# A change to a kernel

A Trainium2 kernel in raw Bass. Each change is traced through the code before it is run; then its result is given, and at the end why.

## The inputs

From the reference program:

~~~python
kernel_name = 'mk_macaron_d1_jaxref_r4_7e7b45'
_drawn_inputs = setup_inputs
def setup_inputs(seed: int=0):
    np.random.seed(seed)
    _w = jnp.asarray
    def _L0_attn_setup():
        import jax, jax.numpy as jnp
        import numpy as np
        DT = 0.01
        DAMP_MIN = 0.0005
        BATCH, SEQ, D_IN, N_STATE = (16, 512, 256, 128)
        key = jax.random.key(seed)
        k1, k2, k3, k4, k5 = jax.random.split(key, 5)
        u = jax.random.normal(k1, (BATCH, SEQ, D_IN), jnp.float32)
        A_real = jnp.minimum(jax.random.normal(k2, (N_STATE,), jnp.float32) * 0.1 - DAMP_MIN, -DAMP_MIN)
        A_imag = jax.random.normal(k3, (N_STATE,), jnp.float32)
        B = jax.random.normal(k4, (N_STATE, D_IN), jnp.float32) * 0.02
        C = jax.random.normal(k5, (D_IN, N_STATE), jnp.float32) * 0.02
        return {'u': u, 'A_real': A_real, 'A_imag': A_imag, 'B': B, 'C': C}
    _L0_attn_in = _L0_attn_setup()
    def _L0_ffn_setup():
        import jax, jax.numpy as jnp
        import numpy as np
        B, S, D, E, F = (2, 512, 256, 8, 1024)
        key = jax.random.key(seed)
        ks = jax.random.split(key, 4)
        return {'hidden_states': jax.random.normal(ks[0], (B, S, D), dtype=jnp.float32), 'Wr': jax.random.normal(ks[1], (D, E), dtype=jnp.float32) * (1.0 / np.sqrt(D)), 'W1': jax.random.normal(ks[2], (E, D, F), dtype=jnp.float32) * (1.0 / np.sqrt(D)), 'b1': jnp.zeros((E, F), dtype=jnp.float32), 'W2': jax.random.normal(ks[3], (E, F, D), dtype=jnp.float32) * (1.0 / np.sqrt(F)), 'b2': jnp.zeros((E, D), dtype=jnp.float32)}
    _L0_ffn_in = _L0_ffn_setup()
    _d = {'L0_attn_u': _L0_attn_in['u'], 'L0_attn_A_real': _L0_attn_in['A_real'], 'L0_attn_A_imag': _L0_attn_in['A_imag'], 'L0_attn_B': _L0_attn_in['B'], 'L0_attn_C': _L0_attn_in['C'], 'L0_ffn_Wr': _L0_ffn_in['Wr'], 'L0_ffn_W1': _L0_ffn_in['W1'], 'L0_ffn_b1': _L0_ffn_in['b1'], 'L0_ffn_W2': _L0_ffn_in['W2'], 'L0_ffn_b2': _L0_ffn_in['b2']}
    _x0 = _d['L0_attn_u']
    _d['L0_attn_u'] = jax.random.normal(jax.random.fold_in(jax.random.key(seed), 1), (1, 4096, 256), dtype=_x0.dtype)
    del _x0
    return _d
def setup_inputs(seed=0):
    import zlib
    import numpy as np
    out = dict(_drawn_inputs(seed))
    spreads = {'L0_ffn_b1': (0.0, 0.279), 'L0_ffn_b2': (0.0, 0.1)}
    factors = {}
    for name, (base, spread) in spreads.items():
        noise = np.random.default_rng([zlib.crc32(name.encode()), seed]).standard_normal(out[name].shape)
        drawn = base * np.exp(spread * noise) if base else spread * noise
        out[name] = jnp.asarray(drawn.astype(out[name].dtype))
    for name, factor in factors.items():
        out[name] = (out[name] * factor).astype(out[name].dtype)
    return out
~~~

## The kernel

This version passes the check below. Parts that the changes do not touch are left out, as marked.

~~~python
# ... lines 1 to 3 stand in the diff
F32 = mybir.dt.float32
F16 = mybir.dt.float16
BF16 = mybir.dt.bfloat16
I32 = mybir.dt.int32
U32 = mybir.dt.uint32
U8 = mybir.dt.uint8
ALU = mybir.AluOpType
ACT = mybir.ActivationFunctionType
AX = mybir.AxisListType.X
ABSMAX = bass.bass_isa.ReduceOp.absmax
P = 128
T = 4096
D = 256
DC = D // P
E = 8
F = 1024
FC = F // P
N = 128
NJ = T // P
CH = 512
CT = CH // P
NC = T // CH
NT = NJ + E - 1
NTE = NT + NT % 2
PAIRS = 2
RW = D + 2
NB = E + 1
GR = 8
RING = 6
EPS = 1e-5
DT = 0.01
BIG = 8192.0
# ... lines 36 to 43 left out
NW = 2 * E
class Chain:
    def __init__(self, engine, sem):
        self.engine, self.sem, self.n = engine, sem, 0
    def link(self, instruction):
        instruction.then_inc(self.sem, 1)
        self.n += 1
        self.engine.wait_ge(self.sem, self.n)
def macaron(nc, A):
# ... lines 53 to 55 left out
    x2_dram = nc.dram_tensor("x_after_ssm", [T, D], F32, kind="Internal").ap()
    ctx = ExitStack()
    with ctx:
        def sb(name, shape, dt=F32):
            return ctx.enter_context(nc.sbuf_tensor(name, shape, dt))
        def sem(name):
            return ctx.enter_context(nc.semaphore(name))
        ARENA = 15872
        big = sb("weights_arena", [P, 2 * E * WB + 4 * ARENA], U8)
        iota_r = sb("iota_r", [P, P])
        part = sb("part", [P, 1])
        part_i = sb("part_i", [P, 1], I32)
        iota_i = sb("iota_i", [P, P], I32)
        ident = sb("ident", [P, P])
        earlier = sb("earlier", [P, P], BF16)
        ones = sb("ones", [P, P], BF16)
        one = sb("one", [P, 1])
        rev = sb("rev", [P, E])
        iota_h = sb("iota_h", [P, P], F16)
        token_h = sb("token_h", [P, NJ, PAIRS], F16)
        token_i = sb("token_i", [P, NJ], I32)
        mhalf = sb("mhalf", [P, NJ])
        wr = sb("wr", [P, DC, E])
        wrc = sb("wrc", [P, DC, NB])
        bt = sb("bt", [P, DC, N])
        ct = sb("ct", [P, D + NB])
        b1t = sb("b1t", [P, E * FC])
        ev = sb("ev", [P, 24])
        turn = sb("turn", [P, 2, CH])
        back = sb("back", [P, 2, CH])
        rho = sb("rho", [P, 1])
        state = sb("state", [P, 2])
# ... lines 88 to 98 left out
        logits = sb("logits", [P, NJ, E])
        records = sb("records", [P, NJ, 4])
        shift, rstd, halfp = (records[:, :, k] for k in range(3))
        nmean = sb("nmean", [P, NJ])
        m2 = sb("m2", [P, NJ])
        sorti = sb("sorti", [P, NT, 3], I32)
        eid = sb("eid", [P, NT], I32)
        def view(at, *shape, dt=F32):
            size = 1
            for s in shape:
                size *= s
            words = size // 2 if dt in (F16, BF16) else size
            assert at + words <= ARENA
            a = big[:, 2 * E * WB + 4 * at:2 * E * WB + 4 * (at + words)].bitcast(dt)
            names = "abcd"[:len(shape)]
            if len(shape) == 1:
                return a
            return a.rearrange("p (" + " ".join(names) + ") -> p " + " ".join(names),
                               **{n: s for n, s in zip(names, shape)})
        xall = view(0, NC, CT, D)
        xt = [view(8192 + k * DC * CH, DC, CH) for k in range(2)]
        xstat = view(10240, NJ, 6)
        xmv = view(10432, NJ, 2)
        xve = view(10496, NJ)
        xneg = view(10528, NJ)
        gbc = view(12608, P)
        onesf = view(13120, P)
        dump = view(13312, DC * F, dt=BF16)
        q1 = view(8320, NJ, NTE, dt=F16)
        sval = view(8960, NJ, NTE, dt=F16)
        place_i = view(9600, 2, NJ, dt=I32)
        place_h = view(9664, 2, NJ, PAIRS, dt=F16)
        onerow = view(10240, NJ, P, dt=F16)
        rt = [view(14336 + 256 * k, E * NJ) for k in range(6)]
        hb = [view(k * 1024, FC, P) for k in range(2)]
        b2b = view(2048, E * D)
        hs = [view(4096 + k * 1024, 2, FC, P, dt=F16) for k in range(2)]
        og = [view(6144 + k * RW, RW) for k in range(2)]
        xg = [view(8192 + k * D, D) for k in range(RING)]
        xng = [view(9728 + k * D, D) for k in range(2)]
        xts = [view(10240 + k * 256, 2, DC, P, dt=F16) for k in range(2)]
        xs = view(0, NJ, RW)
        uns = [view(NJ * RW + k * CT * D, CT, D) for k in range(2)]
        uts = [view(NJ * RW + 2 * CT * D + k * DC * CH, DC, CH) for k in range(2)]
        zz = view(NJ * RW + 2 * CT * D + 2 * DC * CH, 2, CH)
        zb = view(NJ * RW + 2 * CT * D + 2 * DC * CH + 2 * CH, 2, CH)
# ... lines 145 to 150 stand in the diff
        rs = sb("rs", [P, NJ])
        nb = sb("nb", [P, NJ])
        sd = sb("sd", [P, NJ])
        lpart = sb("lpart", [P, CT, E])
        junk = sb("junk", [P, D], BF16)
        banks = ctx.enter_context(nc.psum_tensor("banks", [P, 8 * 512], F32))
        bank = [banks[:, 512 * k:512 * (k + 1)] for k in range(8)]
        dumps = [iota_i[:].bitcast(BF16), junk[:], bank[3][:, 0:D], bank[3][:, D:2 * D]]
        ybanks = banks[:, 4 * 512:8 * 512].rearrange("p (i w) -> p i w", i=CT)
        par_in = sem("par_in")
        xload = [sem(f"xload{c}") for c in range(NC)]
        wload = [sem(f"wload{t}") for t in range(NW)]
        iota_done = sem("iota_done")
        const_done = sem("const_done")
        par_t = sem("par_t")
        par_sb = sem("par_sb")
        dve_chain = sem("dve_chain")
        pool_chain = sem("pool_chain")
        rho_in = sem("rho_in")
        rho_out = sem("rho_out")
        ext_t = sem("ext_t")
        a_stats = sem("a_stats")
        a_nb = sem("a_nb")
        a_t = sem("a_t")
        a_xt = sem("a_xt")
        a_lg = sem("a_lg")
        a_ve = sem("a_ve")
        w_sum = sem("w_sum")
        w_sc = sem("w_sc")
# ... lines 180 to 185 stand in the diff
        inv_done = sem("inv_done")
        S = {}
        for ph in (1, 2):
            S[ph] = {k: sem(f"{k}_{ph}") for k in (
                "diff exps top onehot counts rec_ready rec_stored vals row rowused sorted_sb sorted_all b2in xn turned "
                "xt_hi xt m1 gelu h_hi hsplit m2 o_chain o").split()}
# ... lines 192 to 199 stand in the diff
        x1_chunks = x1_dram.rearrange("(n i p) d -> n p i d", p=P, i=CT)
        x2_chunks = x2_dram.rearrange("(n i p) d -> n p i d", p=P, i=CT)
        def in_slot(k):
            return len(range(k, NT, RING))
# ... lines 204 to 211 left out
            a = big[:, (2 * e + which + LAG) * WB:(2 * e + which + LAG + 1) * WB].bitcast(F32)
            return a if which == 0 else a.rearrange("p (f d) -> p f d", f=FC)
        braw = view(14336, D)
        craw = view(14592, DC, N)
# ... lines 216 to 222 stand in the diff
            def load_x(c):
                sp.dma_start(xall[:, c], u_chunks[c]).then_inc(xload[c], 16)
            load_x(0)
            sp.dma_start(wr[:], A["L0_ffn_Wr"].rearrange("(c p) e -> p c e", p=P)).then_inc(par_in, 16)
            sp.dma_start(araw[:, 0:1], A["L0_attn_A_real"].unsqueeze(1)).then_inc(par_in, 16)
            sp.dma_start(araw[:, 1:2], A["L0_attn_A_imag"].unsqueeze(1)).then_inc(par_in, 16)
            sp.dma_start(braw, A["L0_attn_B"]).then_inc(par_in, 16)
            sp.dma_start(craw, A["L0_attn_C"].rearrange("(c p) n -> p c n", p=P)).then_inc(par_in, 16)
            sp.dma_start(b1raw, A["L0_ffn_b1"].rearrange("e (c p) -> (e c) p", p=P)).then_inc(par_in, 16)
            for c in (1, 2):
                load_x(c)
            for e in range(E):
                for c in {1: (3, 4, 5), 2: (6, 7)}.get(e, ()):
                    load_x(c)
                if e >= E - 2:
                    sp.wait_ge(a_t, (e - E + 3) * NC // 2)
                    sp.wait_ge(a_stats, (e - E + 3) * NC // 2)
                for which, W in enumerate((W1, W2)):
                    at = (2 * e + which + LAG) * WB
# ... lines 242 to 252 stand in the diff
                sp.wait_ge(S[ph]["rec_ready"], 1)
                sp.dma_start(rec_dram[ph].rearrange("(p j) k -> p j k", p=P), records[:]).then_inc(S[ph]["rec_stored"], 16)
            store_records(1)
            load_b2(1)
            for k in range(RING):
                sp.wait_ge(S[1]["scat"][k], 16 * in_slot(k))
            for c in range(NC):
# ... lines 260 to 268 stand in the diff
        def _(pool):
            chain = Chain(pool, pool_chain)
            pool.iota(iota_i[:], [[1, P]], base=0, channel_multiplier=0).then_inc(iota_done, 1)
            pool.iota(part_i[:], [[0, 1]], base=0, channel_multiplier=1).then_inc(iota_done, 1)
            pool.memset(mhalf[:], -0.5).then_inc(iota_done, 1)
            pool.wait_ge(iota_done, 3)
            pool.iota(token_i[:], [[P, NJ]], base=-(T // 2), channel_multiplier=1).then_inc(iota_done, 1)
            pool.wait_ge(rho_in, 1)
            pool.tensor_tensor(ev[:, 13:14], ev[:, 12:13], mhalf[:, 0:1], ALU.pow).then_inc(rho_out, 1)
            pool.wait_ge(a_ve, 1)
            chain.link(pool.tensor_tensor(rstd, xve, mhalf[:], ALU.pow))
            pool.tensor_tensor(shift, xneg, rstd, ALU.mult).then_inc(a_nb, 1)
            def ffn(ph, src, dst):
                s = S[ph]
# ... lines 283 to 289 stand in the diff
                        pool.wait_ge(s["o"], q - RING + 1)
                    for to, source, index in ((xg[k], table, 0), (recf[:, k, :], rec_dram[ph], 1)):
                        if index == 1 and q == 0:
                            pool.wait_ge(s["sorted_all"], 1)
                            pool.wait_ge(s["rec_stored"], 16)
                        pool.indirect_dma_start(to, None, source, bass.IndirectOffsetOnAxis(
# ... lines 296 to 302 left out
                    fetch(q)
                for q in range(NT):
                    scatter(q)
# ... lines 306 to 324 stand in the diff
            def turned_x(c):
                act.wait_ge(a_t, c + 1)
                if c >= 2:
                    act.wait_ge(a_lg, c - 1)
                for d in range(DC):
                    last = act.copy(xt[c % 2][:, d, :], bank[2 * (c % 2) + d][:])
                last.then_inc(a_xt, 1)
            def row_sums(e, which):
                act.wait_ge(wload[2 * e + which], 16)
                src = raw(e, which)
                to = dump if which == 0 else dump.rearrange("p (f d) -> p f d", f=FC)
# ... lines 336 to 338 left out
                act.activation(to, src, ACT.Abs, accum_out=wsum[:, n:n + 1]).then_inc(w_sum, 1)
            def high_part(e, which):
                hi, lo = weight_parts(e, which)
                n = 2 * e + which
                act.wait_ge(w_sc, e + 1)
                if e >= 2:
                    act.wait_ge(w_lo, n - LAG + 1)
# ... lines 346 to 352 stand in the diff
            turned_x(2)
            row_sums(0, 1)
            turned_x(3)
# ... lines 356 to 372 left out
                high_part(e, 1)
                if e == 3:
                    odds(1)
# ... lines 376 to 382 stand in the diff
                        act.wait_ge(s["turned"], q - 1)
                    act.wait_ge(s["gath"][q % RING], q // RING * 32 + 32)
                    act.activation(xng[q % 2], xg[q % RING], ACT.Identity, bias=recf[:, q % RING, 0:1],
                                   scale=recf[:, q % RING, 1:2]).then_inc(s["xn"], 1)
                experts = {}
                def high_x(q):
                    e = experts[q] = act.value_load(eid[0:1, q:q + 1], min_val=0, max_val=E - 1)
                    act.wait_ge(s["turned"], q + 1)
                    if q >= 2:
                        act.wait_ge(s["xt"], q - 1)
                        act.wait_ge(s["m1"], q * 2 - 2)
# ... lines 394 to 403 stand in the diff
                        act.wait_ge(s["m1"], q * 2 + half + 1)
                        if half == 0 and q >= 2:
                            act.wait_ge(s["hsplit"], q * 2 - 2)
                        for f in range(half * 4, half * 4 + 4):
                            src = bank[2 * (q % 2) + half][:, (f % 4) * P:(f % 4 + 1) * P]
                            last = act.activation(hb[q % 2][:, f, :], src, ACT.Gelu,
                                                  bias=b1t[:, bass.ds(e * FC + f, 1)], scale=inv1[:, bass.ds(e, 1)])
                        last.then_inc(s["gelu"], 1)
                    if q + 2 < NT:
                        high_x(q + 2)
                    if q + 3 < NT:
                        norm(q + 3)
# ... lines 416 to 422 stand in the diff
                    j = c * CT + i
                    act.activation(uns[c % 2][:, i, :], xs[:, j, 0:D], ACT.Identity, bias=nb[:, j:j + 1],
                                   scale=rs[:, j:j + 1]).then_inc(s_un, 1)
# ... lines 426 to 432 stand in the diff
            def squares(c):
                act.wait_ge(s_x2, c + 1)
                act.wait_ge(s_nm, c + 1)
                if c >= 1:
                    act.wait_ge(s_sq, c)
                for i in range(CT):
                    j = c * CT + i
                    last = act.activation(dumps[i], xs[:, j, 0:D], ACT.Square, bias=nmean[:, j:j + 1],
                                          accum_out=m2[:, j:j + 1])
                last.then_inc(s_sq, 1)
# ... lines 443 to 447 left out
            for c in range(NC):
                if c + 2 < NC:
                    turned(c + 2)
                if c + 3 < NC:
# ... lines 452 to 454 left out
            squares(NC - 1)
# ... lines 456 to 458 left out
        def _(dve):
            chain = Chain(dve, dve_chain)
            link = chain.link
# ... lines 462 to 472 stand in the diff
            link(dve.memset(records[:, :, 3], 0.0))
            dve.tensor_copy(token_h[:, 0:NJ // 2, :], nmean[:, 0:NJ // 2].unsqueeze(2).to_broadcast([P, NJ // 2, PAIRS]))
            dve.tensor_scalar(token_h[:, NJ // 2:NJ, :],
                              nmean[:, NJ // 2:NJ].unsqueeze(2).to_broadcast([P, NJ // 2, PAIRS]), 1.0, None, ALU.add)
            dve.memset(wrc[:, :, E], 1.0 / D)
            def entry_stats(c):
                dve.wait_ge(xload[c], 16)
                for i in range(CT):
                    last = dve.bn_stats(xstat[:, c * CT + i, :], xall[:, c, i, :])
# ... lines 482 to 486 left out
            def weight_scales(e):
# ... lines 488 to 492 left out
                dve.reciprocal(wscale[:, two], wmag[:, two]).then_inc(w_sc, 1)
# ... lines 494 to 501 left out
            for c in range(DC):
                dve.scalar_tensor_tensor(wrc[:, c, 0:E], bank[5][:, E * FC:E * FC + E], -1.0 / D, wr[:, c, :], ALU.mult,
                                         ALU.add).then_inc(par_sb, 1)
# ... lines 505 to 508 left out
            dve.tensor_copy(ct[:, 0:D], bank[4][:, DC * N:DC * N + D]).then_inc(par_sb, 1)
# ... lines 510 to 528 left out
            dve.scalar_tensor_tensor(col(12), col(11), col(11), col(16), ALU.mult, ALU.add).then_inc(rho_in, 1)
# ... lines 530 to 551 left out
            def product_scales():
                of = lambda t, k: t[:, 0:NW].rearrange("p (e k) -> p k e", k=2)[:, k, :]
# ... lines 554 to 565 left out
            ej = lambda a: a.rearrange("p (e j) -> p e j", e=E)
            swap = lambda a: a.rearrange("p (e j) -> p j e", e=E)
            over_e = lambda a: a.unsqueeze(2).to_broadcast([P, NJ, E])
            top = rt[5][:, 0:NJ]
            first = rt[5][:, NJ:2 * NJ]
            pos = rt[5][:, 2 * NJ:3 * NJ]
            tile = rt[5][:, 3 * NJ:4 * NJ]
            small = lambda k: rt[5][:, 5 * NJ + 8 * k:5 * NJ + 8 * k + 8]
            cnt, tiles, tend, base = small(0), small(1), small(2), small(3)
            onehot = rt[3][:, 0:E * NJ // 2].bitcast(BF16)
            def route_choose(ph):
                s = S[ph]
                link(dve.tensor_reduce(top, logits[:], AX, ALU.max))
                link(dve.tensor_tensor(je(rt[2]), logits[:], over_e(top), ALU.is_equal))
                link(dve.tensor_tensor(je(rt[2]), je(rt[2]), rev[:].unsqueeze(1).to_broadcast([P, NJ, E]), ALU.mult))
                link(dve.tensor_reduce(first, je(rt[2]), AX, ALU.max))
                dve.tensor_tensor(je(onehot), rev[:].unsqueeze(1).to_broadcast([P, NJ, E]), over_e(first),
                                  ALU.is_equal).then_inc(s["onehot"], 1)
                dve.tensor_tensor(je(rt[0]), logits[:], over_e(top), ALU.subtract).then_inc(s["top"], 1)
# ... lines 585 to 620 stand in the diff
                                  token_h[:].unsqueeze(2).to_broadcast([P, NJ, NTE // PAIRS, PAIRS]), ALU.mult) \
                    .then_inc(S[ph]["vals"], 1)
            def route_rows(ph, g):
                of = slice(GR * g, GR * g + GR)
                dve.tensor_tensor(
                    onerow[:, of, :].rearrange("p j (k t) -> p j k t", t=PAIRS),
                    iota_h[:].rearrange("p (k t) -> p k t", t=PAIRS).unsqueeze(1).to_broadcast([P, GR, P // PAIRS, PAIRS]),
                    place_h[:, 0, of, :].unsqueeze(2).to_broadcast([P, GR, P // PAIRS, PAIRS]), ALU.is_equal) \
# ... lines 629 to 645 stand in the diff
                number = bank[1][:, 0:NT]
                upper, empty, token, high = (view(12928 + NTE * k, NT) for k in range(4))
                dve.tensor_scalar(empty, number, 0.0, BIG, ALU.is_equal, ALU.mult)
                link(dve.tensor_scalar(upper, number, 0.0, None, ALU.is_gt))
                link(dve.tensor_tensor(token, number, upper, ALU.subtract))
                link(dve.scalar_tensor_tensor(token, token, float(T // 2), empty, ALU.add, ALU.add))
                dve.tensor_scalar(sorti[:, :, 0], token, float(T - 1), None, ALU.min).then_inc(s["sorted_sb"], 1)
                dve.wait_ge(s["sorted_sb"], 1)
                dve.tensor_scalar(sorti[:, :, 1], sorti[:, :, 0], P - 1, 5, ALU.bitwise_and, ALU.arith_shift_left)
                dve.tensor_copy(sorti[:, :, 2], token)
                link(dve.tensor_scalar(high.bitcast(I32), sorti[:, :, 0], 7, None, ALU.arith_shift_right))
# ... lines 657 to 663 stand in the diff
                    src = bank[6 + q % 2][:, 0:DC * P].rearrange("p (c t) -> p c t", c=DC)
                    sc = xscale[:, bass.ds(e, 1)]
                    dve.wait_ge(s["xt_hi"], q + 1)
                    dve.scalar_tensor_tensor(xts[q % 2][:, 1], src, sc, xts[q % 2][:, 0], ALU.mult, ALU.subtract) \
                        .then_inc(s["xt"], 1)
                def split_h(q):
                    sc = hscale[:, bass.ds(experts[q], 1)]
                    if q >= 2:
                        dve.wait_ge(s["m2"], q - 1)
                    for half in range(2):
# ... lines 674 to 678 left out
                        dve.scalar_tensor_tensor(hs[q % 2][:, 1, f, :], hb[q % 2][:, f, :], sc,
                                                 hs[q % 2][:, 0, f, :], ALU.mult, ALU.subtract).then_inc(s["hsplit"], 1)
                def result(q):
# ... lines 682 to 684 left out
                    dve.wait_ge(s["m2"], q + 1)
# ... lines 686 to 724 left out
            dve.tensor_scalar(xve, xmv[:, :, 1], EPS, None, ALU.add).then_inc(a_ve, 1)
# ... lines 726 to 728 left out
            dve.wait_ge(a_lg, NC)
# ... lines 730 to 749 left out
            route_owners(1)
# ... lines 751 to 756 left out
            bounds_up()
            low_part(7, 0)
            product_scales()
# ... lines 760 to 781 stand in the diff
                    scan = dve.tensor_tensor_scan(zz[:, part_of, :], rho[:].to_broadcast([P, CH]), zz[:, part_of, :],
                                                  state[:, part_of:part_of + 1], ALU.mult, ALU.add)
                scan.then_inc(s_scan, 1)
                if c >= 1:
# ... lines 786 to 796 stand in the diff
                dve.tensor_tensor(hr[c % 2], zb[:, 0, :], zb[:, 1, :], ALU.add).then_inc(s_hr, 1)
            logits_of(NC - 1)
            dve.wait_ge(s_lg, NC)
# ... lines 800 to 816 stand in the diff
                pe.transpose(bank[4][:, DC * N + c * P:DC * N + (c + 1) * P], craw[:, c, :], ident[:])
            pe.transpose(bank[5][:, 0:E * FC], b1raw, ident[0:E * FC, 0:E * FC])
            for c in range(DC):
                last = pe.matmul(bank[5][:, E * FC:E * FC + E], onesf, wr[:, c, :], start=(c == 0), stop=(c == DC - 1))
            last.then_inc(par_t, 1)
            def turn_rows(src, to, done):
                for d in range(DC):
# ... lines 824 to 832 stand in the diff
                    pe.wait_ge(a_xt, c - 1)
                turn_rows(xall[:, c], bank[2 * (c % 2):2 * (c % 2) + 2], a_t)
            entry_turn(0)
            for c in range(NC):
                if c + 1 < NC:
                    entry_turn(c + 1)
                if c == 0:
                    pe.wait_ge(par_sb, DC)
                    for d in range(DC):
                        last = pe.matmul(bank[7][:, 0:NB], craw[:, d, :], wrc[:, d, :], start=(d == 0), stop=(d == DC - 1))
# ... lines 843 to 850 left out
            def largest_bounds():
                pe.wait_ge(g_in, 1)
                pe.transpose(bank[7][0:NW + E, 0:P], bound[:], ident[:]).then_inc(g_t, 1)
                pe.wait_ge(g_max, 1)
                pe.matmul(bank[7][:, 256:256 + NW + E], gbc[0:NW + E, :], ident[0:NW + E, 0:NW + E], start=True,
                          stop=True).then_inc(g_all, 1)
            def route(ph):
                s = S[ph]
                onehot = rt[3][:, 0:E * NJ // 2].bitcast(BF16)
                pe.wait_ge(s["onehot"], 1)
                if ph == 1:
                    pe.wait_ge(par_sb, 1 + DC)
                by_expert = onehot.rearrange("p (j e) -> p e j", e=E)
                counted = [bank[0][:, 256 * k:256 * k + 256].rearrange("p (e j) -> p e j", e=E) for k in range(2)]
# ... lines 865 to 871 stand in the diff
                    for j in range(GR * g, GR * g + GR):
# ... lines 873 to 880 stand in the diff
                    pe.wait_ge(s["xn"], q + 1)
                    if q >= 2:
                        pe.wait_ge(s["xt"], q - 1)
                    for d in range(DC):
                        last = pe.transpose(bank[6 + q % 2][:, d * P:(d + 1) * P], xng[q % 2][:, d * P:(d + 1) * P],
                                            ident[:])
                    last.then_inc(s["turned"], 1)
                def weights_of(q):
                    return pe.snap(pe.value_load(eid[0:1, q:q + 1], min_val=0, max_val=E - 1) * (2 * WB))
# ... lines 890 to 908 left out
                def product2(q, w):
# ... lines 910 to 922 left out
                    last.then_inc(s["m2"], 1)
# ... lines 924 to 941 left out
            def turn_chunk(c):
                if c >= 1:
                    pe.wait_ge(s_uts, c)
                for i in range(CT):
                    pe.wait_ge(s_un, c * CT + i + 1)
                    for d in range(DC):
                        last = pe.transpose(bank[d][:, i * P:(i + 1) * P], uns[c % 2][:, i, d * P:(d + 1) * P], ident[:])
                last.then_inc(s_ut, 1)
            def into_states(c):
                pe.wait_ge(s_uts, c + 1)
                if c >= 1:
                    pe.wait_ge(s_mod, c)
                for d in range(DC):
# ... lines 955 to 972 stand in the diff
            for c in range(NC):
                if c + 1 < NC:
                    into_states(c + 1)
# ... lines 976 to 982 stand in the diff
          "L0_ffn_b2").split()
def kernel(**inputs):
    import concourse.bacc as bacc
    import numpy as np
    from concourse.bass_utils import run_bass_kernel_spmd
# ... lines 988 to 993 left out
~~~

## The check

Each version is built for the chip and then run in the instruction-level simulator with its race detector on. The run must end, and the outputs must be finite and agree with the reference within bounds. A version can fail by a data race, a semaphore race, a deadlock, NaN or inf, wrong values, a read of memory that it has not written, or a refusal by the build. The simulator fills memory that was never written with NaN and refuses most reads of bytes that still belong to an earlier tile.

## Change 1, to the kernel above

~~~diff
--- before.py
+++ after.py
@@ -1,3 +1,4 @@
+import math
 from contextlib import ExitStack
 import concourse.bass as bass
 from concourse import mybir
@@ -145,6 +146,7 @@
         hr = [view(NJ * RW + 2 * CT * D + 2 * DC * CH + 4 * CH + k * CH, CH) for k in range(2)]
         aa = view(11264, 2, CH)
         spare = sb("spare", [P, 1])
+        ln2 = sb("ln2", [P, 1])
         recf = sb("recf", [P, RING, 4])
         stats = sb("stats", [P, 2, 6])
         var1 = sb("var1", [P, NJ])
@@ -180,6 +182,7 @@
         w_hi = sem("w_hi")
         w_lo = sem("w_lo")
         g_in = sem("g_in")
+        owners = sem("owners")
         g_t = sem("g_t")
         g_max = sem("g_max")
         g_all = sem("g_all")
@@ -192,8 +195,9 @@
             S[ph]["gath"] = [sem(f"gath{k}_{ph}") for k in range(RING)]
             S[ph]["scat"] = [sem(f"scat{k}_{ph}") for k in range(RING)]
         s_load = [sem(f"s_load{k}") for k in range(NC)]
-        s_store, s_nb, s_un, s_ut, s_uts, s_g, s_mod, s_hr, s_y, s_lg, s_nm, s_x2, s_sq, s_nb2, s_scan = (
-            sem(n) for n in ("s_store s_nb s_un s_ut s_uts s_g s_mod s_hr s_y s_lg s_nm s_x2 s_sq s_nb2 s_scan").split())
+        s_nb, s_un, s_ut, s_uts, s_g, s_mod, s_hr, s_y, s_lg, s_nm, s_x2, s_sq, s_nb2, s_scan, s_neg, s_lx, s_prod, s_state, s_ext = (
+            sem(n) for n in ("s_nb s_un s_ut s_uts s_g s_mod s_hr s_y s_lg s_nm s_x2 s_sq s_nb2 s_scan s_neg s_lx s_prod s_state s_ext").split())
+        s_stored = [sem(f"s_stored{k}") for k in range(2)]
         W1 = A["L0_ffn_W1"].rearrange("e (c p) f -> e p c f", p=P)
         W2 = A["L0_ffn_W2"].rearrange("e (c p) d -> e p c d", p=P)
         u_chunks = u.rearrange("(n i p) d -> n p i d", p=P, i=CT)
@@ -216,7 +220,7 @@
         b1raw = view(14848, P)[0:E * FC]
         araw = sb("araw", [P, 2])
         NPAR = 6
-        BATCHES = ((0, 1), (1, 3), (3, NC))
+        BATCHES = ((0, 1), (1, 3), (3, 5), (5, NC))
         block = ctx.enter_context(nc.Block())
         @block.sync
         def _(sp):
@@ -242,11 +246,12 @@
                     sp.dma_start(big[:, at:at + WB].bitcast(F32).rearrange("p (c f) -> p c f", c=W.shape[2]), W[e]) \
                         .then_inc(wload[2 * e + which], 16)
             def load_b2(ph):
-                sp.wait_ge(S[ph]["sorted_sb"], 1)
                 if ph == 1:
+                    sp.wait_ge(S[ph]["sorted_sb"], 1)
                     sp.wait_ge(w_lo, 2 * (E - 2) + 2)
                 else:
-                    sp.wait_ge(s_store, 16 * NC)
+                    sp.wait_ge(s_stored[0], 16 * (NC // 2))
+                    sp.wait_ge(s_sq, NC // 2)
                 sp.dma_start(b2b, A["L0_ffn_b2"].rearrange("e d -> (e d)").partition_broadcast(P)) \
                     .then_inc(S[ph]["b2in"], 16)
             def store_records(ph):
@@ -260,9 +265,10 @@
                 sp.dma_start(xs[:, c * CT:(c + 1) * CT, :], x1_chunks[c]).then_inc(s_load[c], 16)
             for c in range(NC):
                 sp.wait_ge(s_x2, c + 1)
-                sp.dma_start(x2_chunks[c], xs[:, c * CT:(c + 1) * CT, 0:D]).then_inc(s_store, 16)
+                sp.dma_start(x2_chunks[c], xs[:, c * CT:(c + 1) * CT, 0:D]).then_inc(s_stored[2 * c // NC], 16)
+                if c == NC - 2:
+                    load_b2(2)
             store_records(2)
-            load_b2(2)
             for k in range(RING):
                 sp.wait_ge(S[2]["scat"][k], 16 * in_slot(k))
         @block.gpsimd
@@ -283,7 +289,8 @@
                 table = src
                 pool.wait_ge(s["sorted_sb"], 1)
                 if ph == 2:
-                    pool.wait_ge(s_store, 16 * NC)
+                    for k in range(2):
+                        pool.wait_ge(s_stored[k], 16 * (NC // 2))
                 def fetch(q):
                     k = q % RING
                     if q >= RING:
@@ -306,19 +313,39 @@
                     if q + RING < NT:
                         fetch(q + RING)
             ffn(1, u, x1_dram)
-            for first, last in BATCHES:
+            def inverse_deviations(k):
+                first, last = BATCHES[k]
                 for c in range(first, last):
                     pool.wait_ge(s_load[c], 16)
                 of = slice(first * CT, last * CT)
-                pool.tensor_scalar(nb[:, of], xs[:, of, D], -1.0, None, ALU.mult)
                 chain.link(pool.tensor_scalar(var1[:, of], xs[:, of, D + 1], EPS, None, ALU.add))
                 chain.link(pool.tensor_tensor(rs[:, of], var1[:, of], mhalf[:, of], ALU.pow))
-                chain.link(pool.tensor_tensor(sd[:, of], rs[:, of], var1[:, of], ALU.mult))
+                pool.wait_ge(s_neg, k + 1)
                 pool.tensor_tensor(nb[:, of], nb[:, of], rs[:, of], ALU.mult).then_inc(s_nb, 1)
+                pool.tensor_tensor(sd[:, of], rs[:, of], var1[:, of], ALU.mult).then_inc(s_nb, 1)
+            def second_norm(of):
+                chain.link(pool.tensor_scalar(m2[:, of], m2[:, of], 1.0 / D, EPS, ALU.mult, ALU.add))
+                chain.link(pool.tensor_tensor(rstd[:, of], m2[:, of], mhalf[:, of], ALU.pow))
+                pool.tensor_tensor(shift[:, of], nmean[:, of], rstd[:, of], ALU.mult).then_inc(s_nb2, 1)
+            zr, zi = zz[:, 0, CH - 1:CH], zz[:, 1, CH - 1:CH]
+            cl, sl = turn[:, 0, CH - 1:CH], turn[:, 1, CH - 1:CH]
+            for k in range(len(BATCHES) - 1):
+                inverse_deviations(k)
+            for c in range(NC - 1):
+                pool.wait_ge(s_scan, c + 1)
+                pool.tensor_tensor(ev[:, 18:19], zr, cl, ALU.mult)
+                pool.tensor_tensor(ev[:, 19:20], zi, cl, ALU.mult)
+                pool.tensor_tensor(ev[:, 20:21], zi, sl, ALU.mult)
+                pool.tensor_tensor(ev[:, 21:22], zr, sl, ALU.mult).then_inc(s_prod, 1)
+                pool.wait_ge(s_prod, c + 1)
+                pool.tensor_tensor(state[:, 0:1], ev[:, 18:19], ev[:, 20:21], ALU.add)
+                pool.tensor_tensor(state[:, 1:2], ev[:, 19:20], ev[:, 21:22], ALU.subtract).then_inc(s_state, 1)
+                if c == 0:
+                    inverse_deviations(len(BATCHES) - 1)
+            pool.wait_ge(s_sq, NC - 1)
+            second_norm(slice(0, NJ - CT))
             pool.wait_ge(s_sq, NC)
-            chain.link(pool.tensor_scalar(m2[:], m2[:], 1.0 / D, EPS, ALU.mult, ALU.add))
-            chain.link(pool.tensor_tensor(rstd, m2[:], mhalf[:], ALU.pow))
-            pool.tensor_tensor(shift, nmean[:], rstd, ALU.mult).then_inc(s_nb2, 1)
+            second_norm(slice(NJ - CT, NJ))
             ffn(2, x2_dram, out)
         @block.scalar
         def _(act):
@@ -346,7 +373,7 @@
                 act.activation(hi, raw(e, which), ACT.Copy, scale=wscale[:, n:n + 1]).then_inc(w_hi, 1)
             def odds(ph):
                 act.wait_ge(S[ph]["diff"], 1)
-                act.activation(rt[1], rt[0], ACT.Exp).then_inc(S[ph]["exps"], 1)
+                act.activation(rt[1], rt[0], ACT.Exp, bias=ln2[:, 0:1]).then_inc(S[ph]["exps"], 1)
             turned_x(0)
             turned_x(1)
             row_sums(0, 0)
@@ -376,7 +403,7 @@
             def ffn(ph):
                 s = S[ph]
                 act.activation(spare[:], mhalf[:, 0:1], ACT.Gelu)
-                act.wait_ge(s["sorted_sb"], 1)
+                act.wait_ge(owners, ph)
                 act.wait_ge(inv_done, 1)
                 def norm(q):
                     if q >= 2:
@@ -394,10 +421,10 @@
                     src = bank[6 + q % 2][:, 0:DC * P].rearrange("p (c t) -> p c t", c=DC)
                     act.activation(xts[q % 2][:, 0], src, ACT.Copy, scale=xscale[:, bass.ds(e, 1)]).then_inc(s["xt_hi"], 1)
                 norm(0)
+                high_x(0)
                 norm(1)
-                high_x(0)
+                high_x(1)
                 norm(2)
-                high_x(1)
                 for q in range(NT):
                     e = experts[q]
                     for half in range(2):
@@ -416,7 +443,7 @@
             ffn(1)
             act.activation(spare[:], mhalf[:, 0:1], ACT.Exp)
             def normalise(c):
-                act.wait_ge(s_nb, 1 + sum(first <= c for first, last in BATCHES[1:]))
+                act.wait_ge(s_nb, 1 + 2 * sum(first <= c for first, last in BATCHES[1:]))
                 if c >= 2:
                     act.wait_ge(s_ut, c - 1)
                 for i in range(CT):
@@ -426,7 +453,7 @@
             def turned(c):
                 act.wait_ge(s_ut, c + 1)
                 if c >= 2:
-                    act.wait_ge(s_lg, c - 1)
+                    act.wait_ge(s_lx, c - 1)
                 for d in range(DC):
                     last = act.copy(uts[c % 2][:, d, :], bank[d])
                 last.then_inc(s_uts, 1)
@@ -462,11 +489,14 @@
             dve.wait_ge(iota_done, 4)
             dve.tensor_copy(iota_r[:], iota_i[:])
             link(dve.tensor_copy(part[:], part_i[:]))
-            dve.memset(onesf, 1.0)
             dve.tensor_scalar(ident[:], iota_r[:], part[:], None, ALU.is_equal).then_inc(const_done, 1)
-            dve.tensor_scalar(earlier[:], iota_r[:], part[:], -1.0, ALU.is_gt, ALU.add)
+            dve.tensor_scalar(onesf, iota_r[:], part[:], -1.0, ALU.is_lt, ALU.mult)
+            link(dve.tensor_scalar(gbc, iota_r[:], part[:], BIG, ALU.is_equal, ALU.mult))
+            link(dve.tensor_tensor(earlier[:], onesf, gbc, ALU.add))
             dve.memset(ones[:], 1.0)
+            dve.memset(onesf, 1.0).then_inc(const_done, 1)
             dve.memset(one[:], 1.0)
+            dve.memset(ln2[:], math.log(2.0))
             dve.tensor_scalar(rev[:], iota_r[:, 0:E], -1.0, float(E), ALU.mult, ALU.add)
             dve.tensor_copy(iota_h[:], iota_r[:])
             dve.tensor_copy(nmean[:], token_i[:])
@@ -585,36 +615,30 @@
             def route_odds(ph):
                 s = S[ph]
                 dve.wait_ge(s["top"], 1)
-                dve.wait_ge(a_nb if ph == 1 else s_nb2, 1)
+                dve.wait_ge(a_nb if ph == 1 else s_nb2, ph)
                 dve.tensor_tensor(je(rt[0]), je(rt[0]), over_e(rstd), ALU.mult).then_inc(s["diff"], 1)
             def route_count(ph):
                 s = S[ph]
                 dve.wait_ge(s["counts"], 1)
-                link(dve.tensor_tensor_scan(rt[4], one[:].to_broadcast([P, E * NJ]), bank[0][:, 256:512], 0.0,
-                                            ALU.mult, ALU.add))
-                ends = ej(rt[4])[:, :, NJ - 1]
-                dve.tensor_tensor(rt[2], rt[4], bank[0][:, 0:256], ALU.add)
-                dve.tensor_tensor(cnt[:, 1:E], ends[:, 1:E], ends[:, 0:E - 1], ALU.subtract)
-                link(dve.tensor_copy(cnt[:, 0:1], ends[:, 0:1]))
+                total, before = (ej(bank[0][:, 256 * k:256 * k + 256]) for k in (1, 0))
+                link(dve.tensor_reduce(cnt, total, AX, ALU.add))
                 link(dve.tensor_scalar(tiles.bitcast(I32), cnt, float(P - 1), None, ALU.add))
                 link(dve.tensor_scalar(tend.bitcast(I32), tiles.bitcast(I32), 7, None, ALU.arith_shift_right))
-                link(dve.tensor_copy(tiles, tend.bitcast(I32)))
-                link(dve.tensor_tensor_scan(tend, one[:].to_broadcast([P, E]), tiles, 0.0, ALU.mult, ALU.add))
-                dve.tensor_tensor(cnt, ends, cnt, ALU.subtract)
-                link(dve.tensor_tensor(tiles, tend, tiles, ALU.subtract))
-                link(dve.scalar_tensor_tensor(base, tiles, float(P), cnt, ALU.mult, ALU.subtract))
-                link(dve.tensor_tensor(ej(rt[2]), ej(rt[2]), base.unsqueeze(2).to_broadcast([P, E, NJ]), ALU.add))
-                link(dve.tensor_tensor(ej(rt[2]), ej(rt[2]), onehot.rearrange("p (j e) -> p e j", e=E), ALU.mult))
-                link(dve.tensor_reduce(pos, swap(rt[2]), AX, ALU.add))
+                link(dve.scalar_tensor_tensor(base, tend.bitcast(I32), float(P), cnt, ALU.mult, ALU.subtract))
+                link(dve.tensor_tensor(total[:, 1:E, 0], total[:, 1:E, 0], base[:, 0:E - 1], ALU.add))
+                link(dve.tensor_tensor_scan(rt[4], one[:].to_broadcast([P, E * NJ]), bank[0][:, 256:512], -1.0,
+                                            ALU.mult, ALU.add))
+                link(dve.tensor_tensor(rt[2], rt[4], bank[0][:, 0:256], ALU.add))
+                with nc.allow_low_precision(reason="whole numbers under 2 ** 24, exact as int32"):
+                    link(dve.tensor_reduce(tile.bitcast(I32), swap(rt[2]), AX, ALU.max))
             def route_tiles(ph):
                 posi = tile.bitcast(I32)
-                link(dve.tensor_copy(posi, pos))
                 dve.tensor_scalar(place_i[:, 0], posi, P - 1, None, ALU.bitwise_and)
                 link(dve.tensor_scalar(place_i[:, 1], posi, 7, None, ALU.arith_shift_right))
                 link(dve.tensor_copy(place_h, place_i.unsqueeze(3).to_broadcast([P, 2, NJ, PAIRS])))
                 pairs = lambda a: a.rearrange("p j (k t) -> p j k t", t=PAIRS)
                 link(dve.tensor_tensor(
-                    pairs(q1), iota_h[:, 0:NTE].rearrange("p (k t) -> p k t", t=PAIRS).unsqueeze(1)
+                    pairs(q1), iota_h[:, int(BIG) // P:int(BIG) // P + NTE].rearrange("p (k t) -> p k t", t=PAIRS).unsqueeze(1)
                     .to_broadcast([P, NJ, NTE // PAIRS, PAIRS]),
                     place_h[:, 1].unsqueeze(2).to_broadcast([P, NJ, NTE // PAIRS, PAIRS]), ALU.is_equal))
                 dve.tensor_tensor(pairs(sval), pairs(q1),
@@ -629,17 +653,18 @@
                     .then_inc(S[ph]["row"], 1)
             def route_owners(ph):
                 ntc = view(12288, NT, E)
+                link(dve.tensor_copy(tiles, tend.bitcast(I32)))
+                link(dve.tensor_tensor_scan(tend, one[:].to_broadcast([P, E]), tiles, 0.0, ALU.mult, ALU.add))
                 link(dve.tensor_tensor(ntc, iota_r[:, 0:NT].unsqueeze(2).to_broadcast([P, NT, E]),
                                        tend.unsqueeze(1).to_broadcast([P, NT, E]), ALU.is_ge))
                 eidf = view(12800, NT)
                 link(dve.tensor_reduce(eidf, ntc, AX, ALU.add))
-                dve.tensor_scalar(eid[:], eidf, float(E - 1), None, ALU.min)
+                dve.tensor_scalar(eid[:], eidf, float(E - 1), None, ALU.min).then_inc(owners, 1)
             def route_weigh(ph):
                 s = S[ph]
                 dve.wait_ge(s["exps"], 1)
                 link(dve.tensor_reduce(halfp, je(rt[1]), AX, ALU.add))
-                link(dve.reciprocal(halfp, halfp))
-                dve.tensor_scalar(halfp, halfp, 0.5, None, ALU.mult).then_inc(s["rec_ready"], 1)
+                dve.reciprocal(halfp, halfp).then_inc(s["rec_ready"], 1)
             def route_sorted(ph):
                 s = S[ph]
                 dve.wait_ge(s["rowused"], NJ // GR)
@@ -657,7 +682,7 @@
                 dve.tensor_tensor(sorti[:, :, 1], sorti[:, :, 1], high.bitcast(I32), ALU.add).then_inc(s["sorted_all"], 1)
             def ffn(ph):
                 s = S[ph]
-                dve.wait_ge(s["sorted_sb"], 1)
+                dve.wait_ge(owners, ph)
                 experts = {}
                 def split_x(q):
                     e = experts[q] = dve.value_load(eid[0:1, q:q + 1], min_val=0, max_val=E - 1)
@@ -760,22 +785,33 @@
             low_part(7, 1)
             ffn(1)
             both = lambda a: a.unsqueeze(1).to_broadcast([P, 2, CH])
-            cl, sl = turn[:, 0, CH - 1:CH], turn[:, 1, CH - 1:CH]
-            zr, zi = zz[:, 0, CH - 1:CH], zz[:, 1, CH - 1:CH]
             def logits_of(c):
+                of = slice(c * CT, (c + 1) * CT)
+                if c + 1 < NC:
+                    dve.wait_ge(s_y, c + 1)
+                    scores, from_x, mean = ybanks[:, :, D:D + E], ybanks[:, :, D + NB:D + NB + E], ybanks[:, :, D + E]
+                else:
+                    dve.wait_ge(s_ext, 1)
+                    ext, from_x = (bank[2][:, 64 * k:64 * k + 4 * w].rearrange("p (i e) -> p i e", e=w)
+                                   for k, w in ((0, NB), (1, E)))
+                    scores, mean = ext[:, :, 0:E], ext[:, :, E]
+                dve.scalar_tensor_tensor(nmean[:, of], mean, -1.0, xs[:, of, D], ALU.mult, ALU.subtract).then_inc(s_nm, 1)
+                dve.wait_ge(s_nb, 2 * sum(first <= c for first, last in BATCHES))
+                link(dve.tensor_tensor(lpart[:], from_x, sd[:, of].unsqueeze(2).to_broadcast([P, CT, E]), ALU.mult))
+                dve.tensor_tensor(logits[:, of, :], lpart[:], scores, ALU.add).then_inc(s_lg, 1)
+            def add_y(c):
                 dve.wait_ge(s_y, c + 1)
-                of = slice(c * CT, (c + 1) * CT)
-                dve.scalar_tensor_tensor(nmean[:, of], ybanks[:, :, D + E], -1.0, xs[:, of, D], ALU.mult, ALU.subtract) \
-                    .then_inc(s_nm, 1)
-                link(dve.tensor_tensor(lpart[:], ybanks[:, :, D + NB:D + NB + E],
-                                       sd[:, of].unsqueeze(2).to_broadcast([P, CT, E]), ALU.mult))
-                dve.tensor_tensor(logits[:, of, :], lpart[:], ybanks[:, :, D:D + E], ALU.add).then_inc(s_lg, 1)
-            def add_y(c):
                 rows = xs[:, c * CT:(c + 1) * CT, 0:D]
                 dve.tensor_tensor(rows, rows, ybanks[:, :, 0:D], ALU.add).then_inc(s_x2, 1)
-            dve.wait_ge(s_nb, len(BATCHES))
+            for begin, end in BATCHES:
+                for c in range(begin, end):
+                    dve.wait_ge(s_load[c], 16)
+                of = slice(begin * CT, end * CT)
+                dve.tensor_scalar(nb[:, of], xs[:, of, D], -1.0, None, ALU.mult).then_inc(s_neg, 1)
             for c in range(NC):
                 dve.wait_ge(s_g, c + 1)
+                if c >= 1:
+                    dve.wait_ge(s_state, c)
                 dve.tensor_tensor(zz, turn[:], both(bank[2]), ALU.mult).then_inc(s_mod, 1)
                 dve.wait_ge(s_mod, c + 1)
                 for part_of in range(2):
@@ -786,11 +822,6 @@
                     logits_of(c - 1)
                     add_y(c - 1)
                 dve.wait_ge(s_scan, c + 1)
-                if c + 1 < NC:
-                    dve.tensor_tensor(ev[:, 20:21], zi, sl, ALU.mult)
-                    link(dve.tensor_tensor(ev[:, 21:22], zr, sl, ALU.mult))
-                    dve.scalar_tensor_tensor(state[:, 0:1], zr, cl, ev[:, 20:21], ALU.mult, ALU.add)
-                    link(dve.scalar_tensor_tensor(state[:, 1:2], zi, cl, ev[:, 21:22], ALU.mult, ALU.subtract))
                 link(dve.tensor_tensor(zb, zz, back[:], ALU.mult))
                 if c >= 2:
                     dve.wait_ge(s_y, c - 1)
@@ -800,17 +831,17 @@
             route_choose(2)
             add_y(NC - 1)
             route_count(2)
+            route_odds(2)
             route_tiles(2)
             for g in range(NJ // GR):
                 route_rows(2, g)
-            route_odds(2)
-            route_owners(2)
             route_weigh(2)
             route_sorted(2)
+            route_owners(2)
             ffn(2)
         @block.tensor
         def _(pe):
-            pe.wait_ge(const_done, 1)
+            pe.wait_ge(const_done, 2)
             pe.wait_ge(par_in, 16 * NPAR)
             for c in range(DC):
                 pe.transpose(bank[4][:, c * N:(c + 1) * N], braw[:, c * P:(c + 1) * P], ident[:])
@@ -824,9 +855,9 @@
                     for i in range(CT):
                         last = pe.transpose(to[d][:, i * P:(i + 1) * P], src[:, i, d * P:(d + 1) * P], ident[:])
                 last.then_inc(done, 1)
-            def idle(times, width=P):
+            def idle(times, to, width=P):
                 for _ in range(times):
-                    pe.matmul(bank[2][:, 0:width], ident[:], turn[:, 0, 0:width], start=True, stop=True)
+                    pe.matmul(to[:, 0:width], ident[:], turn[:, 0, 0:width], start=True, stop=True)
             def entry_turn(c):
                 pe.wait_ge(xload[c], 16)
                 if c >= 2:
@@ -865,7 +896,7 @@
                 pe.matmul(counted[0], earlier[:], by_expert, start=True, stop=True)
                 pe.matmul(counted[1], ones[:], by_expert, start=True, stop=True).then_inc(s["counts"], 1)
                 if ph == 2:
-                    idle(16)
+                    idle(24, bank[2])
                 pe.wait_ge(s["vals"], 1)
                 for g in range(NJ // GR):
                     pe.wait_ge(s["row"], g + 1)
@@ -873,8 +904,8 @@
                         last = pe.matmul(bank[1][:, 0:NTE], onerow[:, j, :], sval[:, j, :], start=(j == 0), stop=(j == NJ - 1))
                     last.then_inc(s["rowused"], 1)
                 if ph == 2:
-                    idle(12)
-                pe.wait_ge(s["sorted_sb"], 1)
+                    idle(24, bank[2])
+                pe.wait_ge(owners, ph)
             def ffn(ph):
                 s = S[ph]
                 def turn_tile(q):
@@ -955,18 +986,32 @@
                     last = pe.matmul(bank[2], bt[:, d, :], uts[c % 2][:, d, :], start=(d == 0), stop=(d == DC - 1))
                 last.then_inc(s_g, 1)
             def out_of_states(c):
+                last_one = c + 1 == NC
+                if last_one:
+                    pe.wait_ge(s_mod, NC)
                 if c >= 1:
                     pe.wait_ge(s_lg, c)
                     pe.wait_ge(s_x2, c)
                 for i in range(CT):
+                    to = bank[2][:, 64 + i * E:64 + (i + 1) * E] if last_one else ybanks[:, i, D + NB:D + NB + E]
                     for d in range(DC):
-                        pe.matmul(ybanks[:, i, D + NB:D + NB + E], uts[c % 2][:, d, i * P:(i + 1) * P], wrc[:, d, 0:E],
-                                  start=(d == 0), stop=(d == DC - 1))
+                        last = pe.matmul(to, uts[c % 2][:, d, i * P:(i + 1) * P], wrc[:, d, 0:E],
+                                         start=(d == 0), stop=(d == DC - 1))
+                last.then_inc(s_lx, 1)
+                if c + 2 >= NC:
+                    idle(8 if c + 2 == NC else 16, bank[0])
                 pe.wait_ge(s_hr, c + 1)
+                if last_one:
+                    for i in range(CT):
+                        last = pe.matmul(bank[2][:, i * NB:(i + 1) * NB], hr[c % 2][:, i * P:(i + 1) * P], ct[:, D:D + NB],
+                                         start=True, stop=True)
+                    last.then_inc(s_ext, 1)
+                width = D if last_one else D + NB
                 for i in range(CT):
-                    last = pe.matmul(ybanks[:, i, 0:D + NB], hr[c % 2][:, i * P:(i + 1) * P], ct[:], start=True, stop=True)
+                    last = pe.matmul(ybanks[:, i, 0:width], hr[c % 2][:, i * P:(i + 1) * P], ct[:, 0:width], start=True,
+                                     stop=True)
                 last.then_inc(s_y, 1)
-            idle(10, CH)
+            idle(12, bank[2], CH)
             turn_chunk(0)
             into_states(0)
             turn_chunk(1)
@@ -976,7 +1021,6 @@
                 if c + 2 < NC:
                     turn_chunk(c + 2)
                 out_of_states(c)
-            idle(8)
             route(2)
             ffn(2)
 INPUTS = ("L0_attn_u L0_attn_A_real L0_attn_A_imag L0_attn_B L0_attn_C L0_ffn_Wr L0_ffn_W1 L0_ffn_b1 L0_ffn_W2 "
~~~

### Trace

1. Hunks in order.
 - `ln2` is a new [P,1] tile. Semaphores `owners`, `s_neg`, `s_lx`, `s_prod`, `s_state`, `s_ext` and `s_stored[0..1]` are new, and `s_store` is gone.
 - `BATCHES` grows to four.
 - SP: `load_b2(2)` moves to c == 6, behind `s_stored[0]` and `s_sq`.
 - Pool: `inverse_deviations`, the carried `state` and `second_norm` in two slices.
 - ACT: `Exp` takes `ln2`, `ffn` waits on `owners`, `high_x` is reordered, `normalise` and `turned` get new counts.
 - DVE: `earlier` is rebuilt through `onesf` and `gbc`; route counting, tiles, owners and weights change; `logits_of(7)` reads bank 2; `route_odds` and `route_owners` move.
 - PE: `idle` takes a bank; the last `out_of_states` splits its products between bank 2 and `ybanks`.

2. Does the new `earlier` still give positions? `earlier[k,m]` is -1 for m<k, 8192 at m==k, otherwise 0, all exact in bf16. The product gives 8192·onehot[m] minus the count of later partitions. The scan starts at -1, so the owner holds 8192 + zero-based position. Another expert's entry is at most 39·128 = 4992, below 8192, so the max picks the owner. `& 127` drops 8192, and `>> 7` yields tile + 64. `iota_h[:, 64:104]` lies inside 128 columns. Sound.

3. Does the padding reach the scan? `base` = 128·tiles - cnt, and base[e-1] is added to `total[:,e,0]`, e = 1..7, before the scan. That is a VectorE fp32 write to PSUM, which is legal. Each of the two reads of bank 0 in that chain takes one PSUM tensor. Integer `tend` is kept for `route_owners`, which turns it into a running sum. Its place in `rt[5]` (15616 and up) has no writer between in the printed lines.

4. `ln2`: exp(x + ln 2) sums to twice the old sum, and its reciprocal is the old 0.5/sum. The memset precedes the DVE op that raises `diff`. `onesf` is overwritten only after the linked `earlier`; PE waits for `const_done` 2. Closed.

5. Could `load_b2(2)` overwrite live `xs`? `b2b` is words 2048..4096. A row is 258 words, so this touches rows j = 7..15, chunks 1..3. The SP stream has met `s_x2` >= 7, then waits for `s_stored[0]` = 64 (chunks 0..3, since `2 * c // NC` is 0 there) and `s_sq` >= 4. Store, squares, normalise and add of those chunks are behind it. Chunk 7's add and store are not needed for either wait, so no cycle.

6. Pool carry. At c=0 it waits `s_scan` 1, writes ev 18..21, waits `s_prod` 1, writes `state` and raises `s_state` 1. DVE at c=1 waits `s_state` 1 before overwriting `zz`. At c=6 the value is 7, which DVE takes at c=7. The pool does not run for c=7. Both operands are SBUF. Consistent.

7. `s_nb` counts: batches raise 2, 4, 6, 8. `normalise(0)` waits 1, c=1 waits 3, c=3 waits 5, c=5 waits 7: each is that batch's `nb`. `logits_of(7)` waits 8, so all `sd` exist. `s_neg` reaches 4 before the DVE loop, so the fourth batch inside the pool loop cannot block the first chunk. `s_nb2` gets two increments; `wait_ge(..., ph)` asks for 2 in phase 2. Closed.

8. PE banks in the last chunk. `pe.wait_ge(s_mod, NC)` frees bank 2 from the DVE read before `from_x` is written at columns 64..96. Columns 0..36 take `ext`, then `s_ext`. The following y products go to banks 4..7, other banks than those DVE reads. `idle` on bank 0 at c=6 comes after `into_states(7)` waited `s_uts` 8, so ACT is done with it. No collision.

9. What does DVE know when it leaves `logits_of(NC - 1)`? Formerly `dve.wait_ge(s_y, c + 1)` stood first, so every PE read of `hr` was finished. Now c=7 takes the else arm: `dve.wait_ge(s_ext, 1)`. `s_ext` is raised by the last of the four small products; the four wide products `pe.matmul(ybanks[:, i, 0:width], hr[c % 2][:, i * P:(i + 1) * P], ...)` follow it and raise `s_y` 8. They read hr[1]. Does anything after reuse those bytes before `s_y` 8?

10. Offsets: NJ*RW = 32·258 = 8256; + 2048 for `uns` = 10304; + 2048 for `uts` = 12352 (`zz`); `zb` 13376; `hr` begins at 12352 + 4·512 = 14400. hr[0] is 14400..14912, hr[1] is 14912..15424. `rt[2]` is 14336 + 512 = 14848..15104, and `rt[3]` is 15104..15360. Both overlap hr[1].

11. DVE order after the loop: `logits_of(NC - 1)`, `dve.wait_ge(s_lg, NC)`, `route_choose(2)`, then `add_y(NC - 1)`. `s_lg` is DVE's own increment. `route_choose(2)` reduces into `top` in rt[5], then `link(dve.tensor_tensor(je(rt[2]), logits[:], over_e(top), ALU.is_equal))` writes all 256 words of rt[2], hence hr[1] columns 0..191, the stationary operands of y products i = 0 and 1. `onehot` in rt[3] covers columns 192 to 319 (128 words), touching i = 1 and 2.

12. Is there another edge? DVE's highest `s_y` wait before these writes is 7, in `add_y(6)`. Its waits on `s_nb`, `s_nm`/`s_lg` and its chain say nothing of PE's final products. `s_y` 8 is awaited in `add_y(7)`, after the writes. `s_ext` covers only products up to its own: the Trainium skill's overview says engines run in parallel and are ordered only by semaphores. PE may well be finished in time, but nothing orders it. The hunks and listing adjoin here, so no hidden line stands between.

13. Remaining place: `route_owners(2)` reads `iota_r`, which `squares` uses as a dump; any restoring line is left out, so nothing is decided there. Putting the `owners` wait in place of the `sorted_sb` wait ahead of the `value_load`s matches the new increment on the write of `eid`.

14. Forecast: the arithmetic, counts and bank use hold. The write of rt[2] and rt[3] by DVE against PE's reads of hr[1] is unordered on every schedule, because the split of `s_y` into `s_ext` and `s_y` removed the protecting wait. A race detector should report that first; finite values would probably still be right.

Verdict before the run: it fails with a data race (chance of passing: 12 in 100).

### Result

The version failed with a data race.

~~~text
RaceCondition: Single-core race (core 0)
WRITE(weights_arena) without proper synchronization with prior op READ(weights_arena) which is PE instruction #3272, but this WRITE is only synchronized with PE instructions through #3271.
Prior Instruction I-19502 :  PE Matmult out=[dt.float32@banks_set+2048:[[4096, 128], [1, 256]]] in=[dt.float32@ct_set:[[265, 128], [1, 256]], dt.float32@weights_arena_set+47680:[[48640, 128], [1, 128]]] start_tensor_calc=True stop_tensor_calc=True tile_size=(128, 128) tile_position=(0, 0) 
Current Instruction I-9972 : DVE TensorTensor wait:S[dve_chain]>=182 out=[dt.float32@weights_arena_set+47616:[[48640, 128], [1, 256]]] in=[dt.float32@logits_set:[[256, 128], [1, 256]], dt.float32@weights_arena_set+48384:[[48640, 128], [1, 32], [0, 8]]] op=AluOpType.is_equal  update:S[dve_chain]++1
~~~

## Trying a fix

Step 11 found it. Less the arena's 32768 words, the WRITE at 47616 is word 14848, `rt[2]`; PE's READ at 47680 is word 14912, `hr[1]`. Instruction 3271 ends at `s_ext`. The last `hr` needs bytes that `route_choose(2)` does not write.

~~~diff
--- before.py
+++ after.py
@@ -144,5 +144,6 @@
         zz = view(NJ * RW + 2 * CT * D + 2 * DC * CH, 2, CH)
         zb = view(NJ * RW + 2 * CT * D + 2 * DC * CH + 2 * CH, 2, CH)
-        hr = [view(NJ * RW + 2 * CT * D + 2 * DC * CH + 4 * CH + k * CH, CH) for k in range(2)]
+        hr = [view(NJ * RW + 2 * CT * D + 2 * DC * CH + 4 * CH + k * CH, CH) for k in range(2)] * (NC // 2)
+        hr[NC - 1] = view(NJ * RW, CH)
         aa = view(11264, 2, CH)
         spare = sb("spare", [P, 1])
@@ -826,5 +827,5 @@
                 if c >= 2:
                     dve.wait_ge(s_y, c - 1)
-                dve.tensor_tensor(hr[c % 2], zb[:, 0, :], zb[:, 1, :], ALU.add).then_inc(s_hr, 1)
+                dve.tensor_tensor(hr[c], zb[:, 0, :], zb[:, 1, :], ALU.add).then_inc(s_hr, 1)
             logits_of(NC - 1)
             dve.wait_ge(s_lg, NC)
@@ -1004,10 +1005,10 @@
                 if last_one:
                     for i in range(CT):
-                        last = pe.matmul(bank[2][:, i * NB:(i + 1) * NB], hr[c % 2][:, i * P:(i + 1) * P], ct[:, D:D + NB],
+                        last = pe.matmul(bank[2][:, i * NB:(i + 1) * NB], hr[c][:, i * P:(i + 1) * P], ct[:, D:D + NB],
                                          start=True, stop=True)
                     last.then_inc(s_ext, 1)
                 width = D if last_one else D + NB
                 for i in range(CT):
-                    last = pe.matmul(ybanks[:, i, 0:width], hr[c % 2][:, i * P:(i + 1) * P], ct[:, 0:width], start=True,
+                    last = pe.matmul(ybanks[:, i, 0:width], hr[c][:, i * P:(i + 1) * P], ct[:, 0:width], start=True,
                                      stop=True)
                 last.then_inc(s_y, 1)
~~~

Chunk 7's `hr` moves to words 8256 to 8768, in `uns[0]`, whose last reads, the turns of chunk 6, precede `s_g` 8. `route_choose(2)` writes none of these words; `q1` does at 8320, but only after `add_y(7)` waits for `s_y` 8. No memory or semaphore is added, and the early choice of experts stays. The remaining risk is a later fault in phase 2 that this race hid. Chance of passing: 84 in 100.

The patched version passed the check.

The run confirms that the last `hr`, at words 8256 to 8768, no longer meets the early writes, and no second fault shows; the patched version was not run on a chip. This cures the fault, since the racing bytes are no longer shared and no wait is added. It gives up nothing of the change: `route_choose(2)` may still start before `s_y` 8. The 32768 words subtracted above are the weight slots in front of the views, not the whole arena, whose rows hold 48640 words.

## Why change 1 failed

An increment covers only the work that precedes it. The Trainium skill's overview calls unsynchronised concurrent access to the same memory a real hazard, so on a chip the last products could read overwritten operands. Before the change, `logits_of` itself began with `dve.wait_ge(s_y, c + 1)`, and that wait kept the shared words safe. How often PE would finish first was not measured.

The trace in hindsight. The forecast was right, with the right cause. Steps 9 to 12 decided it.

Step 1 is false in saying that `turned` gets a new count: the count stays `c - 1`, and only the semaphore changes, from `s_lg` to `s_lx`. Step 12 names `s_nm` among the waits of DVE, but in the printed lines DVE only raises it; the missing order is as the step says.

Step 3 is false in "Each of the two reads of bank 0 in that chain". There are four: the reduce, the add on `total`, the scan and the add into `rt[2]`. Each still takes one PSUM tensor, so the conclusion holds.

Step 13 is false in "`iota_r`, which `squares` uses as a dump". The printed `dumps` list holds `iota_i`, `junk` and the two halves of bank 3, and `iota_r` is a separate tensor, so there was nothing to restore. Step 14's "finite values would probably still be right" is a guess that no run shows.

To carry over. When a change lets a consumer go on at an earlier increment than before, as by splitting a completion semaphore, list what the old, later wait also protected, especially buffers aliased in an arena that the consumer's engine writes next.
